# A change to a kernel

A Trainium2 kernel in raw Bass. Each change is traced through the code before it is run; then its result is given, and at the end why.

## The inputs

The reference program's inputs, by name, type and shape:

~~~text
x: float32 [12500, 128]
src: int32 [412500]
dst: int32 [412500]
edge_attr_64: float32 [412500, 64]
L0_gnn_W_in: float32 [128, 128]
L0_gnn_b_in: float32 [128]
L0_gnn_W_out: float32 [128, 128]
L0_gnn_b_out: float32 [128]
L0_gnn_w_ih: float32 [384, 256]
L0_gnn_w_hh: float32 [384, 128]
L0_gnn_b_ih: float32 [384]
L0_gnn_b_hh: float32 [384]
L1_gnn_W1: float32 [320, 128]
L1_gnn_b1: float32 [128]
L1_gnn_W2: float32 [128, 128]
L1_gnn_b2: float32 [128]
L1_gnn_Wa: float32 [64, 1]
L1_gnn_ba: float32 [1]
~~~

## The kernel

This version passes the check below. Parts that the changes do not touch are left out, as marked.

~~~python
import concourse.bass as bass
from concourse import mybir
import numpy as np
F32 = mybir.dt.float32
I32 = mybir.dt.int32
BF16 = mybir.dt.bfloat16
ALU = mybir.AluOpType
ACT = mybir.ActivationFunctionType
AXX = mybir.AxisListType.X
P = 128
N, D, E, BOND = 12500, 128, 412500, 64
NB = -(-N // P)
NPAD = NB * P
LAST = N - (NB - 1) * P
HU, HV = 13, 8
BK = HU * HV
TP = 125
TT = E // TP
assert TP * TT == E and BK >= NB
RING = 16
HALF = RING // 2
QUAD = 4
TURNS = -(-(E // P + NB) // RING)
SLOTS = TURNS * RING
assert SLOTS >= (E + NB * (P - 1)) // P
SG = 27
SCOLS = P * SG
assert SCOLS >= SLOTS + RING
HS = SLOTS // 2
SIDE = HS * P
A_TURNS, B_TURNS = 112, 110
S_TURNS = A_TURNS + B_TURNS
assert A_TURNS * RING >= (SIDE + NB * (P - 1)) // P
assert B_TURNS * RING >= (E - SIDE + 2 * NB * (P - 1)) // P
# ... lines 35 to 40 stand in the diff
PT = 10
PIECES = 3 * D
XW = PIECES // 2
IDS = BOND
XS = IDS + 2
REC = XS + D + 1
WIN = REC - BOND
# ... lines 48 to 56 left out
class Chain:
    def __init__(self, engine, sem):
        self.engine, self.sem, self.base, self.turn, self.per, self.n = engine, sem, 0, 0, 0, 0
    def loop(self, turn, per):
        self.turn, self.per, self.n = turn, per, 0
    def end(self, turns):
        assert self.n == self.per, (self.n, self.per)
        self.base += turns * self.per
        self.turn, self.per, self.n = 0, 0, 0
    def mark(self, instruction):
        instruction.then_inc(self.sem, 1)
        self.n += 1
        if self.per == 0:
            self.base += 1
            self.n = 0
            return self.base
        return self.n
    def wait(self, mark=None):
        if self.per == 0:
            self.engine.wait_ge(self.sem, self.base if mark is None else mark)
        else:
            mark = self.n if mark is None else mark
            self.engine.wait_ge(self.sem, self.turn * self.per + (self.base + mark))
    def link(self, instruction):
        self.mark(instruction)
        self.wait()
class Core:
    def __init__(self, nc, ins, out):
# ... lines 85 to 96 stand in the diff
        self.ones = sb("ones", [P, P], BF16)
        self.ones_f = sb("ones_f", [P, P])
        self.zeros_b = sb("zeros_b", [P, 2], BF16)
        self.iota_b = sb("iota_b", [P, P], BF16)
        self.p3 = sb("p3", [P, NB + 1, XW])
        self.p3_flat = self.p3[:, :, :].rearrange("p a b -> p (a b)")
        self.p3_b = self.p3_flat.bitcast(BF16).rearrange("p (b d) -> p b d", d=PIECES)
        self.acc = sb("acc", [P, NB + 1, D + 1])
        self.acc_flat = self.acc[:, :, :].rearrange("p a b -> p (a b)")
        self.ring = sb("ring", [P, RINGW])
        self.tab = sb("tab", [P, S_COLS], I32)
        self.blk_s = sb("blk_s", [P, S_COLS], BF16)
        self.blk_d = sb("blk_d", [P, SCOLS], BF16)
        self.run = sb("run", [P, 2 * (NB + 1)])
        self.small = sb("small", [P, 512])
        self.flag = sb("flag", [1, 1], I32)
        self.w = sb("w", [P, 4 * D + 3 * 3 * D + 3 * D])
        self.rows = sb("rows", [1, 3 * D + 3 * D + D])
        self.b2 = sb("b2", [P, D])
        self.ba = sb("ba", [P, 1])
        self.sum_out = self.p3_flat[:, 0:(NB + 1) * (D + 1)].rearrange("p (b d) -> p b d", d=D + 1)
        self.spare = self.p3_flat[:, (NB + 1) * (D + 1):(NB + 1) * XW]
        self.bank = [nc.alloc_psum_tensor(f"bank{n}", [P, 512], F32) for n in range(8)]
        self.iota_p = self.bank[7][:, 0:P]
        def dram(name, shape, dt=F32):
# ... lines 122 to 128 stand in the diff
        self.d_tables = (dram("dst_slot_starts", [1, SCOLS], I32), dram("dst_slot_blocks", [1, SCOLS], I32),
# ... lines 130 to 135 stand in the diff
        self.s_xpad = nc.alloc_semaphore("x_padded_out")
    def part(self, first, words):
        return self.ring[:, first:first + words]
    def sem(self, name):
        self.stage_sems.append(self.nc.alloc_semaphore(name))
        return self.stage_sems[-1]
    def sems(self, name, n):
        return [self.sem(f"{name}{k}") for k in range(n)]
# ... lines 144 to 147 left out
def load_constants_and_count(c):
    nc, ins = c.nc, c.ins
    s_const, s_w, s_ids, s_edge = c.sem("const_in"), c.sem("weights_in"), c.sem("ids_in"), c.sem("shift_in")
    s_fill, s_pads, s_pk = c.sem("fills"), c.sem("pads_out"), c.sem("pairs_made")
    s_dig, s_cnt, s_cntd, s_out = c.sem("digits_ready"), c.sem("digits_counted"), c.sem("counts_done"), c.sem("ids_out")
# ... lines 153 to 158 left out
    after = scratch[:, 7000:7000 + TT // 2].bitcast(BF16)
# ... lines 160 to 166 left out
    blank = c.part(0, REC)
# ... lines 168 to 174 left out
    with nc.Block() as block:
        @block.sync
        def _(sp):
            sp.dma_start(raw[:, 0, 0:TT], ins["src"].rearrange("(p t) -> p t", p=TP)).then_inc(s_ids, 16)
            sp.dma_start(raw[:, 1, 0:TT], ins["dst"].rearrange("(p t) -> p t", p=TP)).then_inc(s_ids, 16)
            sp.wait_ge(s_fill, 1)
            with nc.allow_non_contiguous_dma(reason="one id per partition"):
                sp.dma_start(raw[0:TP - 1, 1, TT:TT + 1],
                             ins["dst"].rearrange("(p t) -> p t", p=TP)[1:TP, 0:1]).then_inc(s_edge, 16)
# ... lines 184 to 190 stand in the diff
            for k in range(COPIES):
                sp.dma_start(bonds_out[k], bonds[k]).then_inc(c.s_copy[k], 16)
            sp.wait_ge(s_pk, 2)
            sp.dma_start(c.ids_d[0:E, :].rearrange("(p t) k -> p (t k)", p=TP),
                         pairs.rearrange("p t k -> p (t k)")).then_inc(s_out, 16)
            sp.wait_ge(s_cs, 1)
            sp.dma_start(c.cnt_dram[0:1, :].rearrange("o (u v) -> (o u) v", u=HU), cs).then_inc(s_out, 16)
            sp.wait_ge(s_out, 112)
        @block.scalar
        def _(act):
            act.dma_start(c.consts[:, :], ins["consts"]).then_inc(s_const, 16)
# ... lines 202 to 208 left out
            act.dma_start(c.b2[:, :], ins["b2"].to_broadcast([P, D])).then_inc(s_w, 16)
            act.dma_start(c.ba[:, :], ins["ba"].to_broadcast([P, 1])).then_inc(s_w, 16)
# ... lines 211 to 220 left out
        def _(dve):
# ... lines 222 to 237 left out
            with dve.Fori(0, HSTEPS // 2) as i:
                step.loop(i, 4)
                for n in range(2):
                    ids = raw[:, 1, bass.ds((2 * i + n) * HC, HC)]
# ... lines 242 to 259 left out
        def _(pe):
# ... lines 261 to 265 left out
            with pe.Fori(0, HSTEPS // 2) as i:
                for n in range(2):
                    pe.wait_ge(s_dig, 4 * i + 2 * n + 2)
                    for t in range(0, HC, CG):
                        last = nc.tensor.matmul(cross, us[n][:, t:t + CG, :].rearrange("p t d -> p (t d)"),
                                                vs[n][:, t:t + CG, :].rearrange("p t d -> p (t d)"),
                                                start=False, stop=False)
                    last.then_inc(s_cnt, 1)
            nc.tensor.matmul(cross, zero16[:, 0:1].to_broadcast([TP, CG * HU]),
                             zero16[:, 0:1].to_broadcast([TP, CG * HV]), start=False, stop=True).then_inc(s_cntd, 1)
            pe.wait_ge(s_cross, 1)
            for t in range(CG):
                last = nc.tensor.matmul(counts, c.ident[0:CG * HU, t * HU:(t + 1) * HU],
                                        cross_s[:, t * HV:(t + 1) * HV], start=(t == 0), stop=(t == CG - 1))
            last.then_inc(s_cntd, 1)
def make_slot_tables(c, jobs, label):
    nc = c.nc
    s_in, s_step, s_made, s_out = (c.sem(label + "_counts_in"), c.sem(label + "_steps"), c.sem(label + "_made"),
                                   c.sem(label + "_out"))
    cnt = c.small[:, 0:BK]
    tmp = c.small[:, BK:2 * BK]
    tiles_i = c.small[:, 2 * BK:3 * BK].bitcast(I32)
    tiles = c.small[:, 3 * BK:4 * BK]
    upto, zero, rest = c.part(0, BK), c.part(128, BK), c.part(256, BK)
# ... lines 290 to 296 stand in the diff
                sp.dma_start(cnt, c.cnt_dram[row:row + 1, :].to_broadcast([P, BK])).then_inc(s_in, 16)
                sp.wait_ge(s_made, 4 * k + 4)
                sp.dma_start(c.run_dram[row:row + 1, :], rest[0:1, :]).then_inc(s_out, 16)
                made = (c.part(576, sg).bitcast(I32), c.part(640, sg).bitcast(I32), c.part(512, sg).bitcast(BF16)[:, 0:sg])
                for table, values in zip(tables, made):
                    sp.dma_start(table[:, col:col + P * sg].rearrange("o (p s) -> (o p) s", p=P),
                                 values).then_inc(s_out, 16)
            sp.wait_ge(s_out, 64 * len(jobs))
        @block.vector
# ... lines 306 to 312 stand in the diff
                starts, blocks = c.part(576, sg).bitcast(I32), c.part(640, sg).bitcast(I32)
                nodes = c.part(512, sg).bitcast(BF16)[:, 0:sg]
# ... lines 315 to 331 stand in the diff
                step.link(nc.vector.tensor_tensor_scan(tiles, cnt, zero, 0.0, ALU.add, ALU.add))
# ... lines 333 to 341 stand in the diff
    nc = c.nc
    s_step, s_h, s_rank, s_pos = c.sem("sort_steps"), c.sem("sort_hot"), c.sem("sort_ranks"), c.sem("sort_positions")
    s_run, s_go, s_bond = c.sem("sort_run_in"), c.sem("sort_go"), c.sem("sort_bonds_in")
    s_sc, s_bsc = c.sems("sort_scattered", PT), c.sems("sort_bonds_scattered", PT)
    pairs = c.acc_flat[0:TP, 0:2 * TT].bitcast(I32).rearrange("p (t k) -> p t k", k=2)
    pair = c.small[0:TP, 0:2 * PT].bitcast(I32).rearrange("p (k b) -> p k b", k=PT)
    hi_i = c.small[0:TP, 32:33].bitcast(I32)
    hi = c.small[0:TP, 33:34]
# ... lines 350 to 353 left out
    tmp, junk = c.part(1000, NB)[0:TP, :], c.part(1200, NB)[0:TP, :]
# ... lines 355 to 358 left out
    with nc.Block() as block:
        @block.sync
        def _(sp):
            sp.dma_start(run, c.run_dram[0:1, 0:NB].to_broadcast([TP, NB])).then_inc(s_run, 16)
# ... lines 363 to 463 left out
def slot_values(c, engine, row, first, n):
    most = {S_STARTS: SIDE, D_STARTS: E}.get(row, NB)
    return c.nc.values_load_multi_w_load_instructions(
        c.tab[row:row + 1, bass.ds(first, n)], engines=(engine,), min_val=0, max_val=most,
        skip_runtime_bounds_check_because="make_slot_tables clamps them")[1]
def sum_in_first(c):
    nc = c.nc
    s_tab, s_ready, s_zero, s_step, s_go = (c.sem("p_tables"), c.sem("p_iota"), c.sem("p_zeroed"), c.sem("p_steps"),
                                            c.sem("p_go"))
    s_ids, s_g = c.sems("p_ids_in", RING), c.sems("p_gathered", RING)
    s_idx, s_hot, s_hist, s_agg, s_acc = (c.sem("p_index"), c.sem("p_hot"), c.sem("p_hist"), c.sem("p_summed"),
                                          c.sem("p_added"))
    s_counted, s_cnt, s_out = c.sem("p_counted"), c.sem("p_counts"), c.sem("p_counts_out")
    PAIRS, BANKS, W = RING // 2, 4, D + 1
    gath = c.part(0, RING * W).rearrange("p (k r) -> p k r", k=RING)
    top = RING * W
# ... lines 480 to 484 left out
    ids = [c.part(top + n * 4 * HALF, 4 * HALF).bitcast(I32).rearrange("p (s k j) -> p s k j", s=2, k=HALF) for n in range(2)]
# ... lines 486 to 489 left out
    idf = c.small[:, 0:32].rearrange("p (s k j) -> p s k j", s=2, k=HALF)
    lo = c.small[:, 32:48].rearrange("p (s k) -> p s k", s=2)
# ... lines 492 to 494 left out
    gidx = [c.small[:, 96 + 8 * g:104 + 8 * g].bitcast(I32) for g in range(2)]
    counts = [c.bank[4 + s][0:1, 0:QUAD * NB] for s in range(2)]
    with nc.Block() as block:
# ... lines 498 to 518 left out
        def _(dve):
# ... lines 520 to 549 left out
            with dve.Fori(0, HS // RING) as i:
                step.loop(i, 2 * 6)
                for g in range(2):
                    decode(i, 1 - g, ahead=g)
                    blocks = slot_values(c, mybir.EngineType.DVE, D_BLOCKS, i * RING + g * HALF, HALF)
                    for k in range(g * HALF, (g + 1) * HALF):
                        r, cols = k // 2, slice(k % 2 * W, (k % 2 + 1) * W)
                        if k % 2 == 0:
                            dve.wait_ge(s_agg, i * PAIRS + (PAIRS + r + 1))
                        to = c.acc[:, bass.ds(blocks[k % HALF], 1), :].rearrange("p o d -> p (o d)")
# ... lines 560 to 583 left out
        def _(pe):
# ... lines 585 to 597 left out
            with pe.Fori(0, HS // RING) as i:
                for r in range(PAIRS):
# ... lines 600 to 604 left out
                    for k in range(2 * r, 2 * r + 2):
                        pe.wait_ge(s_g[k], 16 * i + 16)
                        last = nc.tensor.matmul(c.bank[r % BANKS][:, k % 2 * W:(k % 2 + 1) * W], hot[:, k, :], gath[:, k, :],
                                                start=True, stop=True)
                    last.then_inc(s_agg, 1)
            for s in range(2):
                last = nc.tensor.matmul(counts[s], c.zeros_b[:, 0:1], c.zeros_b[:, 0:1].to_broadcast([P, QUAD * NB]),
                                        start=False, stop=True, skip_group_check=True)
            last.then_inc(s_counted, 1)
def sort_records(c):
    nc = c.nc
    s_tab, s_run, s_first, s_step = c.sem("r_tables"), c.sem("r_run_in"), c.sem("r_first"), c.sem("r_steps")
    s_ids, s_bond, s_sc = c.sems("r_ids_in", RING), c.sems("r_bonds_in", RING), c.sems("r_scattered", RING)
    s_idf, s_hot, s_t, s_tc = c.sem("r_ids_read"), c.sem("r_hot"), c.sem("r_turned"), c.sem("r_turned_copied")
    s_rank, s_read, s_x, s_xv, s_pos, s_go = (c.sem("r_ranks"), c.sem("r_ranks_read"), c.sem("r_x_done"),
# ... lines 620 to 622 left out
    top = RING * REC
    ids = c.part(top, 2 * RING).bitcast(I32).rearrange("p (k r) -> p k r", k=RING)
# ... lines 625 to 635 left out
    idf = [c.small[:, 16 * n:16 * n + 16].rearrange("p (k j) -> p k j", j=2) for n in range(2)]
    lo, hi, late = c.small[:, 32:40], c.small[:, 40:48], c.small[:, 48:56]
    hi_i = c.small[:, 56:64].bitcast(I32)
    posf = c.small[:, 64:80].rearrange("p (q j) -> p q j", j=QUAD)
    pos = c.small[:, 80:80 + RING].bitcast(I32)
    run = c.run[0:1, :].rearrange("p (s b) -> p s b", s=2)
    ranks = c.bank[0][:, 0:QUAD * BK1].rearrange("p (k b) -> p k b", k=QUAD)
    turned = [c.bank[1 + n][:, 0:QUAD * P // 2].bitcast(BF16).rearrange("p (k b) -> p k b", k=QUAD) for n in range(2)]
    found = [c.bank[3 + n][:, :].rearrange("p (k d) -> p k d", k=QUAD) for n in range(2)]
    with nc.Block() as block:
        @block.sync
# ... lines 647 to 655 stand in the diff
                for k, start in zip(range(g * HALF, (g + 1) * HALF), starts):
                    sp.dma_start(ids[:, k, :], c.ids_d[bass.ds(start, P), :]).then_inc(s_ids[k], 16)
            def load_bonds(i, g):
                starts = slot_values(c, mybir.EngineType.SP, D_STARTS, i * RING + g * HALF, HALF)
                for k, start in zip(range(g * HALF, (g + 1) * HALF), starts):
                    sp.wait_ge(s_sc[k], 16 * i)
                    sp.dma_start(rec[:, k, 0:BOND], c.bond_d[bass.ds(start, P), :]).then_inc(s_bond[k], 16)
            load_ids(0, 0)
            for part in range(SPARTS):
                for k in range(COPIES):
                    if part == 0 and k < 2 or k == part + 1:
                        sp.wait_ge(c.s_copy[k], 16)
                with sp.Fori(part * (TURNS // SPARTS), (part + 1) * (TURNS // SPARTS)) as i:
                    load_ids(i, 1)
# ... lines 670 to 676 stand in the diff
            nc.vector.memset(rec[:, :, REC - 1], 1.0).then_inc(s_first, 1)
            dve.wait_ge(s_first, 1)
            def decode(i, g, ahead=0):
                a, b = g * HALF, (g + 1) * HALF
                for k in range(a, b):
                    dve.wait_ge(s_ids[k], 16 * i + (16 * ahead + 16))
                dve.wait_ge(s_xv, i * (2 * QUADS) + (2 * QUADS * ahead + 2 * (2 * g)))
                step.mark(nc.vector.tensor_scalar(hi_i, ids[:, a:b, 0], 7, None, ALU.logical_shift_right))
                nc.vector.tensor_copy(idf[g], ids[:, a:b, :]).then_inc(s_idf, 1)
                dve.wait_ge(s_idf, i * 2 + (2 * ahead + g + 3))
# ... lines 687 to 689 left out
                nc.vector.tensor_tensor(hot[g], lo.unsqueeze(2).to_broadcast([P, HALF, P]),
                                        c.iota_p.unsqueeze(1).to_broadcast([P, HALF, P]), ALU.is_equal).then_inc(s_hot, 1)
                step.wait()
# ... lines 693 to 717 left out
        def _(pe):
# ... lines 719 to 730 left out
            def turn_hot(i, q):
                pe.wait_ge(s_hot, i * 4 + (2 * (q // 2) + 1))
                pe.wait_ge(s_tc, i * QUADS + (q + 1))
                for j in range(QUAD):
                    last = nc.tensor.transpose(turned[q % 2][:, j, :], hot[q // 2][:, QUAD * q % HALF + j, :], c.ident_b[:, :])
                last.then_inc(s_t, 1)
            def rank(i, q):
                pe.wait_ge(s_hot, i * 4 + (2 * (q // 2) + 2))
                for j in range(QUAD):
                    last = count(c.before, j, q)
# ... lines 741 to 749 left out
            def find(i, q):
                blocks = slot_values(c, mybir.EngineType.PE, D_BLOCKS, i * RING + QUAD * q, QUAD)
                pe.wait_ge(s_tc, i * QUADS + (q + 3))
                pe.wait_ge(s_xv, i * (2 * QUADS) + 2 * (q + 1))
                for j in range(QUAD):
                    x = c.p3_b[:, bass.ds(blocks[j], 1), :].rearrange("p o d -> p (o d)")
                    for n in (2, 1, 0):
                        last = nc.tensor.matmul(found[q % 2][:, j, :], hot_t[q % 2][:, j, :], x[:, n * D:(n + 1) * D],
# ... lines 758 to 771 left out
        def _(act):
# ... lines 773 to 776 left out
            with act.Fori(0, TURNS) as i:
                for q in range(QUADS):
# ... lines 779 to 783 left out
                    nc.scalar.copy(rec[:, ks, IDS:IDS + 2], idf[q // 2][:, QUAD * q % HALF:QUAD * q % HALF + QUAD, :]).then_inc(s_xv, 1)
# ... lines 785 to 787 left out
        def _(pool):
            pool.wait_ge(s_first, 1)
            for s in range(2):
                with pool.Fori(s * (TURNS // 2), (s + 1) * (TURNS // 2)) as i:
                    for q in range(QUADS):
                        pool.wait_ge(s_pos, i * QUADS + (q + 1))
                        pool.wait_ge(s_xv, i * (2 * QUADS) + (2 * q + 6))
                        pool.sem_inc(s_go, 1)
                        for k in range(QUAD * q, QUAD * (q + 1)):
                            pool.indirect_dma_start(
                                out=c.edges[s], out_offset=bass.IndirectOffsetOnAxis(ap=pos[:, k:k + 1], axis=0),
                                in_=rec[:, k, :], in_offset=None).then_inc(s_sc[k], 16)
            for k in range(RING):
                pool.wait_ge(s_sc[k], 16 * TURNS)
# ... lines 802 to 826 stand in the diff
            def load_ids(u, g):
# ... lines 828 to 855 stand in the diff
            nc.vector.memset(gath[:, :, D:W], 1.0).then_inc(s_zero, 1)
            nc.vector.memset(c.sum_out, 0.0).then_inc(s_zero, 1)
# ... lines 858 to 921 stand in the diff
            with pool.Fori(0, HS // RING) as i:
                for g in range(2):
                    pool.wait_ge(s_idx, i * 2 + (g + 3))
                    pool.wait_ge(s_agg_in, i * PAIRS + PAIRS // 2 * (g + 1))
                    pool.sem_inc(s_go, 1)
                    for k in range(g * HALF, (g + 1) * HALF):
                        pool.indirect_dma_start(
                            out=gath[:, k, 0:D], out_offset=None, in_=c.ins["x"],
                            in_offset=bass.IndirectOffsetOnAxis(ap=gidx[g][:, k % HALF:k % HALF + 1], axis=0),
                        ).then_inc(s_g[k], 16)
        @block.tensor
# ... lines 933 to 950 stand in the diff
                if r == 0:
                    pe.wait_ge(s_hot_in, u + 1)
                pe.wait_ge(s_acc_in, u * HALF + (2 * r + 2))
                for k in range(2 * r, 2 * r + 2):
                    pe.wait_ge(s_g[g * HALF + k], 16 * i + 16)
# ... lines 956 to 974 stand in the diff
    s_y, s_var, s_std, s_h, s_ht, s_htc = c.sem("n_y"), c.sem("n_var"), c.sem("n_std"), c.sem("n_h"), c.sem("n_ht"), c.sem("n_htc")
    s_pq, s_pc, s_qc, s_hout, s_qout = c.sem("n_pq"), c.sem("n_p_copied"), c.sem("n_q_copied"), c.sems("n_h_out", 2), c.sems("n_q_out", 2)
# ... lines 977 to 979 left out
    W = D + 1
    node_sum = c.sum_out
    nodes = c.acc[:, :, 0:D]
# ... lines 983 to 997 left out
    gates, cand = c.bank[2:4], c.bank[4:6]
    one = c.ones_f[0:1, 0:P]
    row = lambda n, width=D: c.rows[0:1, n * D:n * D + width]
# ... lines 1001 to 1006 stand in the diff
                sp.dma_start(col_out[:, 1:2], ins["b_out"]).then_inc(s_col, 16)
            def load(b, n):
                sp.wait_ge(s_y, b + 1)
                sp.dma_start(xs[n], c.x_pad[bass.ds(b * P, P), :]).then_inc(s_in[n], 16)
            with sp.Fori(0, NB // 2) as i:
                for n in range(2):
# ... lines 1013 to 1018 stand in the diff
            nc.vector.memset(col_in, 0.0).then_inc(s_zero, 1)
            nc.vector.memset(col_out, 0.0).then_inc(s_zero, 1)
# ... lines 1021 to 1029 left out
            nc.vector.tensor_copy(c.weight(W_IH1, 3 * D), c.bank[0][:, 0:3 * D]).then_inc(s_folded, 1)
            nc.vector.tensor_copy(c.weight(W_IH2, 3 * D), c.bank[1][:, 0:3 * D]).then_inc(s_folded, 1)
            nc.vector.tensor_copy(bias[:, 0:3 * D], c.bank[2][:, 0:3 * D]).then_inc(s_folded, 1)
            nc.vector.tensor_copy(bias[:, 3 * D:4 * D], c.bank[3][:, 0:D]).then_inc(s_folded, 1)
# ... lines 1034 to 1209 left out
def messages(c):
    nc = c.nc
    s_zero, s_step, s_go = c.sem("m_zeroed"), c.sem("m_steps"), c.sem("m_go")
    s_ld, s_g = c.sems("m_loaded", RING), c.sems("m_gathered", RING)
    s_idx, s_hot, s_t, s_tc, s_x = c.sem("m_index"), c.sem("m_onehot"), c.sem("m_transposed"), c.sem("m_t_copied"), c.sem("m_pre_done")
    s_pre, s_w, s_msg, s_agg, s_acc = c.sem("m_pre_added"), c.sem("m_weights"), c.sem("m_msg"), c.sem("m_sum_done"), c.sem("m_added")
    EW = BOND + 2
    top = RING * EW
# ... lines 1218 to 1228 left out
    lo = [c.small[:, 16 + 8 * g:24 + 8 * g] for g in range(2)]
    gidx = [c.small[:, 64 + 8 * g:72 + 8 * g].bitcast(I32) for g in range(2)]
    t_bank, b_bank, x_bank, sums = c.bank[0:2], c.bank[2:4], c.bank[4:6], c.bank[6:8]
    PAIRS, QUADS = RING // 2, RING // QUAD
# ... lines 1233 to 1401 left out
def finish(c):
    nc = c.nc
    s_go = c.sem("go5")
# ... lines 1405 to 1410 left out
    s_o, s_out = c.sem("f_norm"), c.sem("f_out")
# ... lines 1412 to 1418 left out
    with nc.Block() as block:
# ... lines 1420 to 1458 left out
        def _(dve):
# ... lines 1460 to 1487 left out
            with dve.Fori(0, NB) as i:
                y = nodes[:, bass.ds(i, 1), :].rearrange("p o d -> p (o d)")
                nc.vector.tensor_scalar(y, y, mv[:, bass.ds(i, 1), 0], rstd[:, bass.ds(i, 1)],
                                        ALU.subtract, ALU.mult).then_inc(s_o, 1)
# ... lines 1492 to 1499 left out
def kernel(x, src, dst, edge_attr_64, L0_gnn_W_in, L0_gnn_b_in, L0_gnn_W_out, L0_gnn_b_out, L0_gnn_w_ih,
           L0_gnn_w_hh, L0_gnn_b_ih, L0_gnn_b_hh, L1_gnn_W1, L1_gnn_b1, L1_gnn_W2, L1_gnn_b2, L1_gnn_Wa, L1_gnn_ba):
    import concourse.bacc as _bacc
    from concourse.bass_utils import run_bass_kernel_spmd as _run
    a = np.asarray
    t = lambda m: np.ascontiguousarray(a(m).T)
# ... lines 1506 to 1512 stand in the diff
        "w_hh": t(L0_gnn_w_hh), "W1a": W1[:D], "W1b": W1[D:2 * D], "W1c": W1[2 * D:], "W2": a(L1_gnn_W2),
        "Wa": a(L1_gnn_Wa), "b_in": a(L0_gnn_b_in)[:, None], "b_out": a(L0_gnn_b_out)[:, None],
        "b_ih": a(L0_gnn_b_ih)[None], "b_hh": a(L0_gnn_b_hh)[None], "b1": a(L1_gnn_b1)[None],
# ... lines 1516 to 1525 left out
~~~

## The check

Each version is built for the chip and then run in the instruction-level simulator with its race detector on. The run must end, and the outputs must be finite and agree with the reference within bounds. A version can fail by a data race, a semaphore race, a deadlock, NaN or inf, wrong values, a read of memory that it has not written, or a refusal by the build. The simulator fills memory that was never written with NaN and refuses most reads of bytes that still belong to an earlier tile.

## Change 1, to the kernel above

~~~diff
--- before.py
+++ after.py
@@ -35,6 +35,18 @@
 SG_S = A_TURNS * RING // P
 S_COLS = 2 * P * SG_S
 assert S_COLS >= S_TURNS * RING + RING
+QW = 4
+QUADROWS = QW * P
+QPS = 5
+QSTEPS = HS // HALF
+QSIDE = QSTEPS // 2 * QPS
+assert QSIDE >= (SIDE + NB * (QUADROWS - 1)) // QUADROWS
+assert QSIDE >= (E - SIDE + NB * (P - 1) + NB * (QUADROWS - 1)) // QUADROWS
+SG_Q = 5
+Q_COLS = QSIDE + P * SG_Q
+assert P * SG_Q >= QSIDE + QPS
+MIX = 16
+assert MIX >= HALF + QPS and (QSTEPS + 1) * MIX <= S_COLS
 HC, CG = 110, 5
 HSTEPS = TT // HC
 assert HSTEPS * HC == TT and HSTEPS % 2 == 0 and HC % CG == 0 and CG * HU <= P
@@ -85,12 +97,13 @@
         self.nc, self.ins, self.out = nc, ins, out
         def sb(name, shape, dt=F32):
             return nc.alloc_sbuf_tensor(name, shape, dt)
-        self.consts = sb("consts", [P, 3 * P + SG + SG_S])
+        self.consts = sb("consts", [P, 3 * P + SG + SG_S + SG_Q])
         self.iota = self.consts[:, 0:P]
         self.ident = self.consts[:, P:2 * P]
         self.before_f = self.consts[:, 2 * P:3 * P]
         self.slotno = self.consts[:, 3 * P:3 * P + SG]
         self.slotno_s = self.consts[:, 3 * P + SG:3 * P + SG + SG_S]
+        self.slotno_q = self.consts[:, 3 * P + SG + SG_S:3 * P + SG + SG_S + SG_Q]
         self.before = sb("before", [P, P], BF16)
         self.after = sb("after", [P, P], BF16)
         self.ident_b = sb("ident_b", [P, P], BF16)
@@ -122,7 +135,7 @@
             return nc.dram_tensor(name, shape, dt).ap()
         self.ids_d = dram("ids_by_dst", [E + P, 2], I32)
         self.bond_d = dram("bonds_by_dst", [E + P, BOND])
-        self.edges = [dram("edges_a", [SIDE + P, REC]), dram("edges_b", [SIDE + P, REC])]
+        self.edges = [dram("edges_a", [SIDE + QUADROWS, REC]), dram("edges_b", [SIDE + QUADROWS, REC])]
         self.x_pad = dram("x_padded", [NPAD, D])
         self.cnt_dram = dram("bucket_counts", [3, BK])
         self.run_dram = dram("bucket_starts", [3, BK])
@@ -130,6 +143,8 @@
                          dram("dst_slot_nodes", [1, SCOLS], BF16))
         self.s_tables = (dram("src_slot_starts", [1, S_COLS], I32), dram("src_slot_blocks", [1, S_COLS], I32),
                          dram("src_slot_nodes", [1, S_COLS], BF16))
+        self.q_tables = (dram("quad_starts", [1, Q_COLS], I32), dram("quad_blocks", [1, Q_COLS], I32),
+                         dram("quad_nodes", [1, Q_COLS], BF16))
         self.h_dram = dram("h_rows", [NPAD, D])
         self.q_dram = dram("q_rows", [NPAD, D])
         self.s_copy = [nc.alloc_semaphore(f"bonds_copied{k}") for k in range(COPIES)]
@@ -184,7 +199,8 @@
             sp.wait_ge(s_pads, 1)
             sp.dma_start(c.ids_d[E:E + P, :], pad_ids).then_inc(s_out, 16)
             for edges in c.edges:
-                sp.dma_start(edges[SIDE:SIDE + P, :], blank).then_inc(s_out, 16)
+                sp.dma_start(edges[SIDE:SIDE + QUADROWS, :].rearrange("(p k) r -> p k r", k=QW),
+                             blank.unsqueeze(1).to_broadcast([P, QW, REC])).then_inc(s_out, 16)
             sp.dma_start(c.bond_d[E:E + P, :], blank_x[:, 0:BOND]).then_inc(s_out, 16)
             sp.dma_start(c.x_pad[N:NPAD, :], blank_x[0:NPAD - N, :]).then_inc(s_out, 16)
             sp.dma_start(c.x_pad[0:N, :], ins["x"]).then_inc(c.s_xpad, 16)
@@ -290,7 +306,7 @@
     with nc.Block() as block:
         @block.sync
         def _(sp):
-            for k, (row, slotno, tables, col, limit) in enumerate(jobs):
+            for k, (row, slotno, tables, col, limit, shift_by) in enumerate(jobs):
                 sg = slotno.shape[1]
                 if k:
                     sp.wait_ge(s_made, 4 * k)
@@ -306,7 +322,7 @@
         def _(dve):
             step = Chain(dve, s_step)
             step.link(nc.vector.memset(zero, 0.0))
-            for k, (row, slotno, tables, col, limit) in enumerate(jobs):
+            for k, (row, slotno, tables, col, limit, shift_by) in enumerate(jobs):
                 sg = slotno.shape[1]
                 grid = c.part(1024, sg * BK).rearrange("p (s b) -> p s b", b=BK)
                 past, shift, start = (c.part(384 + n * SG, sg) for n in range(3))
@@ -315,17 +331,17 @@
                 dve.wait_ge(s_in, 16 * k + 16)
                 if k:
                     dve.wait_ge(s_out, 64 * k)
-                step.link(nc.vector.tensor_scalar(tiles_i, cnt, float(P - 1), None, ALU.add))
-                step.link(nc.vector.tensor_scalar(tiles_i, tiles_i, 7, None, ALU.logical_shift_right))
+                step.link(nc.vector.tensor_scalar(tiles_i, cnt, float((1 << shift_by) - 1), None, ALU.add))
+                step.link(nc.vector.tensor_scalar(tiles_i, tiles_i, shift_by, None, ALU.logical_shift_right))
                 step.link(nc.vector.tensor_copy(tiles, tiles_i))
                 step.link(nc.vector.tensor_tensor_scan(upto, tiles, zero, 0.0, ALU.add, ALU.add))
-                step.link(nc.vector.scalar_tensor_tensor(tmp, tiles, -float(P), cnt, ALU.mult, ALU.add))
+                step.link(nc.vector.scalar_tensor_tensor(tmp, tiles, -float(1 << shift_by), cnt, ALU.mult, ALU.add))
                 step.link(nc.vector.tensor_tensor(grid, upto.unsqueeze(1).to_broadcast([P, sg, BK]),
                                                   slotno.unsqueeze(2).to_broadcast([P, sg, BK]), ALU.is_le))
                 step.link(nc.vector.reduce_sum(past, grid, AXX))
                 step.link(nc.vector.tensor_tensor(grid, grid, tmp.unsqueeze(1).to_broadcast([P, sg, BK]), ALU.mult))
                 step.link(nc.vector.reduce_sum(shift, grid, AXX))
-                step.link(nc.vector.scalar_tensor_tensor(start, slotno, float(P), shift, ALU.mult, ALU.add))
+                step.link(nc.vector.scalar_tensor_tensor(start, slotno, float(1 << shift_by), shift, ALU.mult, ALU.add))
                 nc.vector.tensor_scalar(starts, start, float(limit), None, ALU.min).then_inc(s_made, 1)
                 nc.vector.tensor_scalar(blocks, past, float(NB), None, ALU.min).then_inc(s_made, 1)
                 nc.vector.tensor_scalar(nodes, past, float(NB), float(P), ALU.min, ALU.mult).then_inc(s_made, 1)
@@ -333,9 +349,10 @@
                 nc.vector.tensor_tensor(rest, tiles, cnt, ALU.subtract).then_inc(s_made, 1)
                 dve.wait_ge(s_made, 4 * k + 4)
 def make_dst_tables(c):
-    make_slot_tables(c, [(0, c.slotno, c.d_tables, 0, E)], "dst_tables")
+    make_slot_tables(c, [(0, c.slotno, c.d_tables, 0, E, 7)], "dst_tables")
 def make_src_tables(c):
-    make_slot_tables(c, [(1, c.slotno_s, c.s_tables, 0, SIDE), (2, c.slotno_s, c.s_tables, A_TURNS * RING, SIDE)],
+    make_slot_tables(c, [(1, c.slotno_s, c.s_tables, 0, SIDE, 7), (2, c.slotno_s, c.s_tables, A_TURNS * RING, SIDE, 7),
+                         (1, c.slotno_q, c.q_tables, 0, SIDE, 9), (2, c.slotno_q, c.q_tables, QSIDE, SIDE, 9)],
                      "src_tables")
 S_STARTS, S_BLOCKS, D_STARTS, D_BLOCKS = 0, 32, 64, 96
 def sort_by_dst(c):
@@ -647,9 +664,14 @@
         def _(sp):
             for s in range(2):
                 sp.dma_start(run[:, s, :], c.run_dram[1 + s:2 + s, 0:BK1]).then_inc(s_run, 16)
-            sp.dma_start(c.tab[S_STARTS:S_STARTS + 1, :], c.s_tables[0]).then_inc(s_tab, 16)
-            sp.dma_start(c.tab[S_BLOCKS:S_BLOCKS + 1, :], c.s_tables[1]).then_inc(s_tab, 16)
-            sp.dma_start(c.blk_s[:, :], c.s_tables[2].to_broadcast([P, S_COLS])).then_inc(s_tab, 16)
+            mixed = c.tab[S_BLOCKS:S_BLOCKS + 1, 0:(QSTEPS + 1) * MIX].rearrange("o (u m) -> o u m", m=MIX)
+            sp.dma_start(c.tab[S_STARTS:S_STARTS + 1, 0:Q_COLS], c.q_tables[0]).then_inc(s_tab, 16)
+            sp.dma_start(mixed[:, 0:QSTEPS, 0:HALF],
+                         c.d_tables[1][:, HS:2 * HS].rearrange("o (u k) -> o u k", k=HALF)).then_inc(s_tab, 16)
+            with nc.allow_non_contiguous_dma(reason="five of sixteen"):
+                sp.dma_start(mixed[:, 0:QSTEPS, HALF:HALF + QPS],
+                             c.q_tables[1][:, 0:QSTEPS * QPS].rearrange("o (u k) -> o u k", k=QPS)).then_inc(s_tab, 16)
+            sp.dma_start(c.blk_s[:, 0:Q_COLS], c.q_tables[2].to_broadcast([P, Q_COLS])).then_inc(s_tab, 16)
             def load_ids(i, g):
                 starts = slot_values(c, mybir.EngineType.SP, D_STARTS, i * RING + g * HALF, HALF)
                 sp.wait_ge(s_idf, i * 2 + (g + 1))
@@ -670,7 +692,7 @@
                     load_bonds(i, 0)
                     load_ids(i + 1, 0)
                     load_bonds(i, 1)
-            sp.wait_ge(s_tab, 48)
+            sp.wait_ge(s_tab, 64)
         @block.vector
         def _(dve):
             step = Chain(dve, s_step)
@@ -802,25 +824,25 @@
 def sum_rest(c):
     nc = c.nc
     s_zero, s_step, s_go = c.sem("s_zeroed"), c.sem("s_steps"), c.sem("s_go")
-    s_ids, s_win, s_g = c.sems("s_ids_in", RING), c.sems("s_windows_in", 2 * RING), c.sems("s_gathered", RING)
+    s_ids, s_win, s_g = c.sems("s_ids_in", 2), c.sems("s_windows_in", 4), c.sems("s_gathered", RING)
     s_idx, s_hot_in, s_hot_out = c.sem("s_index"), c.sem("s_hot_in"), c.sem("s_hot_out")
     s_agg_in, s_agg_out, s_acc_in, s_acc_out = (c.sem("s_in_summed"), c.sem("s_out_summed"), c.sem("s_in_added"),
                                                 c.sem("s_out_added"))
-    PAIRS, IN_BANKS, OUT_BANKS, W = RING // 2, 2, 4, D + 1
+    PAIRS, IN_BANKS, W = RING // 2, 2, D + 1
+    GROUPS = ((0, 3), (3, QPS))
     gath = c.part(0, RING * W).rearrange("p (k r) -> p k r", k=RING)
     top = RING * W
     hot_in = c.part(top, RING * P).rearrange("p (k b) -> p k b", k=RING)
     top += RING * P
-    hot_out = c.part(top, RING * P).rearrange("p (k b) -> p k b", k=RING)
-    top += RING * P
+    hot_out = c.part(top, QPS * QW * P).rearrange("p (k b) -> p k b", k=QPS * QW)
+    top += QPS * QW * P
     ids = c.part(top, 2 * RING).bitcast(I32).rearrange("p (k r) -> p k r", k=RING)
     assert top + 2 * RING <= RINGW
-    win = c.spare[:, 0:2 * RING * WIN].rearrange("p (k r) -> p k r", k=2 * RING)
-    idf = c.small[:, 0:2 * HALF].rearrange("p (k j) -> p k j", j=2)
-    lo_in, lo_out = c.small[:, 16:24], [c.small[:, 24 + 8 * h:32 + 8 * h] for h in range(2)]
+    win = c.spare[:, 0:2 * QPS * QW * WIN].rearrange("p (j k r) -> p j k r", j=2 * QPS, k=QW)
+    lo_in, lo_out = c.small[:, 16:24], c.small[:, 24:24 + QPS * QW]
     gidx = [c.small[:, 64 + 8 * g:72 + 8 * g].bitcast(I32) for g in range(2)]
     in_bank = [c.bank[n] for n in range(IN_BANKS)]
-    out_bank = [c.bank[IN_BANKS + n] for n in range(OUT_BANKS)]
+    out_bank = [c.bank[IN_BANKS + n][:, 0:W] for n in range(QPS)]
     with nc.Block() as block:
         @block.sync
         def _(sp):
@@ -828,28 +850,25 @@
                 starts = slot_values(c, mybir.EngineType.SP, D_STARTS, u * HALF + HS, HALF)
                 sp.wait_ge(s_idx, u + 1)
                 for k, start in zip(range(g * HALF, (g + 1) * HALF), starts):
-                    sp.dma_start(ids[:, k, :], c.ids_d[bass.ds(start, P), :]).then_inc(s_ids[k], 16)
-            def load_windows(i, g, edges):
-                for h in range(2):
-                    starts = slot_values(c, mybir.EngineType.SP, S_STARTS, (2 * i + g) * RING + h * HALF, HALF)
-                    for k, start in zip(range(h * HALF, (h + 1) * HALF), starts):
-                        if k % 2 == 0:
-                            sp.wait_ge(s_agg_out, (2 * i + g) * PAIRS + (k // 2 + 1))
-                        sp.dma_start(win[:, g * RING + k, :],
-                                     edges[bass.ds(start, P), IDS:REC]).then_inc(s_win[g * RING + k], 16)
+                    sp.dma_start(ids[:, k, :], c.ids_d[bass.ds(start, P), :]).then_inc(s_ids[g], 16)
+            def load_windows(u, g, edges):
+                starts = slot_values(c, mybir.EngineType.SP, S_STARTS, u * QPS, QPS)
+                for h, (a, b) in enumerate(GROUPS):
+                    for j in range(a, b):
+                        sp.wait_ge(s_agg_out, u * QPS + (j + 1))
+                        sp.dma_start(win[:, g * QPS + j, :, :],
+                                     edges[bass.ds(starts[j], QUADROWS), IDS:REC].rearrange("(p k) r -> p k r", k=QW)
+                                     ).then_inc(s_win[2 * g + h], 16)
             load_ids(0, 0)
             load_ids(1, 1)
-            for edges, first, last in ((c.edges[0], 0, A_TURNS // 2), (c.edges[1], A_TURNS // 2, HS // RING)):
-                with sp.Fori(first, last) as i:
+            for n, edges in enumerate(c.edges):
+                with sp.Fori(n * (QSTEPS // 4), (n + 1) * (QSTEPS // 4)) as i:
                     for g in range(2):
-                        load_windows(i, g, edges)
+                        load_windows(2 * i + g, g, edges)
                         load_ids(2 * i + (g + 2), g)
-            with sp.Fori(HS // RING, S_TURNS // 2) as i:
-                for g in range(2):
-                    load_windows(i, g, c.edges[1])
-            load_windows(S_TURNS // 2, 0, c.edges[1])
-            for k in range(RING):
-                sp.wait_ge(s_ids[k], 16 * (HS // RING + 1))
+            load_windows(QSTEPS, 0, c.edges[1])
+            for g in range(2):
+                sp.wait_ge(s_ids[g], 16 * HALF * (QSTEPS // 2 + 1))
         @block.vector
         def _(dve):
             step = Chain(dve, s_step)
@@ -858,64 +877,58 @@
             dve.wait_ge(s_zero, 2)
             def prepare_in(i, g, ahead=0):
                 a, b = g * HALF, (g + 1) * HALF
-                for k in range(a, b):
-                    dve.wait_ge(s_ids[k], 16 * i + (16 * ahead + 16))
-                step.link(nc.vector.tensor_copy(idf, ids[:, a:b, :]))
-                nc.vector.tensor_scalar(gidx[g], idf[:, :, 0], float(N - 1), None, ALU.min).then_inc(s_idx, 1)
+                dve.wait_ge(s_ids[g], i * (16 * HALF) + 16 * HALF * (ahead + 1))
+                nc.vector.tensor_scalar(gidx[g], ids[:, a:b, 0], N - 1, None, ALU.min).then_inc(s_idx, 1)
                 step.link(nc.vector.tensor_tensor(
-                    lo_in, idf[:, :, 1], c.blk_d[:, bass.ds(i * RING + (HS + RING * ahead + a), HALF)], ALU.subtract))
+                    lo_in, ids[:, a:b, 1], c.blk_d[:, bass.ds(i * RING + (HS + RING * ahead + a), HALF)], ALU.subtract))
                 nc.vector.tensor_tensor(hot_in[:, a:b, :], lo_in.unsqueeze(2).to_broadcast([P, HALF, P]),
                                         c.iota_p.unsqueeze(1).to_broadcast([P, HALF, P]), ALU.is_equal).then_inc(s_hot_in, 1)
             def prepare_out(i, g, h, ahead=0):
-                a, b = h * HALF, (h + 1) * HALF
-                for k in range(g * RING + a, g * RING + b):
-                    dve.wait_ge(s_win[k], 16 * i + (16 * ahead + 16))
+                a, b = GROUPS[h]
+                lo = lo_out[:, a * QW:b * QW]
+                dve.wait_ge(s_win[2 * g + h], i * (16 * (b - a)) + 16 * (b - a) * (ahead + 1))
                 step.link(nc.vector.tensor_tensor(
-                    lo_out[h], win[:, g * RING + a:g * RING + b, 0],
-                    c.blk_s[:, bass.ds((2 * i + (g + 2 * ahead)) * RING + a, HALF)], ALU.subtract))
-                nc.vector.tensor_tensor(hot_out[:, a:b, :], lo_out[h].unsqueeze(2).to_broadcast([P, HALF, P]),
-                                        c.iota_p.unsqueeze(1).to_broadcast([P, HALF, P]), ALU.is_equal).then_inc(s_hot_out, 1)
-            def add_in(u, k, block_of):
-                r, cols = k // 2, slice(k % 2 * W, (k % 2 + 1) * W)
-                if k % 2 == 0:
-                    dve.wait_ge(s_agg_in, u * (PAIRS // 2) + (PAIRS + r + 1))
-                to = c.acc[:, bass.ds(block_of, 1), :].rearrange("p o d -> p (o d)")
-                dve.wait_ge(s_acc_in, u * HALF + (k + 2 * IN_BANKS))
-                nc.vector.tensor_tensor(to, in_bank[r % IN_BANKS][:, cols], to, ALU.add).then_inc(s_acc_in, 1)
-            def add_out(u, k, block_of):
-                r, cols = k // 2, slice(k % 2 * W, (k % 2 + 1) * W)
-                if k % 2 == 0:
-                    dve.wait_ge(s_agg_out, u * PAIRS + (2 * PAIRS + r + 1))
-                to = c.sum_out[:, bass.ds(block_of, 1), :].rearrange("p o d -> p (o d)")
-                dve.wait_ge(s_acc_out, u * RING + (k + 2 * OUT_BANKS))
-                nc.vector.tensor_tensor(to, out_bank[r % OUT_BANKS][:, cols], to, ALU.add).then_inc(s_acc_out, 1)
-            def half_turn(i, g, h, blocks_in):
-                u = 2 * i + g
-                blocks_out = slot_values(c, mybir.EngineType.DVE, S_BLOCKS, u * RING + h * HALF, HALF)
-                for k in range(HALF):
-                    add_out(u, h * HALF + k, blocks_out[k])
-                    if blocks_in and k % 2:
-                        add_in(u, h * QUAD + k // 2, blocks_in[h * QUAD + k // 2])
-                prepare_out(i, 1 - g, h, ahead=g)
+                    lo.rearrange("p (j k) -> p j k", k=QW), win[:, g * QPS + a:g * QPS + b, :, 0],
+                    c.blk_s[:, bass.ds(i * (2 * QPS) + ((g + 2 * ahead) * QPS + a), b - a)]
+                    .unsqueeze(2).to_broadcast([P, b - a, QW]), ALU.subtract))
+                nc.vector.tensor_tensor(hot_out[:, a * QW:b * QW, :], lo.unsqueeze(2).to_broadcast([P, (b - a) * QW, P]),
+                                        c.iota_p.unsqueeze(1).to_broadcast([P, (b - a) * QW, P]),
+                                        ALU.is_equal).then_inc(s_hot_out, 1)
+            def add_in(u, r, blocks):
+                dve.wait_ge(s_agg_in, u * (PAIRS // 2) + (PAIRS + r + 1))
+                for k in range(2 * r, 2 * r + 2):
+                    to = c.acc[:, bass.ds(blocks[k], 1), :].rearrange("p o d -> p (o d)")
+                    dve.wait_ge(s_acc_in, u * HALF + (k + 2 * IN_BANKS))
+                    nc.vector.tensor_tensor(to, in_bank[r % IN_BANKS][:, k % 2 * W:(k % 2 + 1) * W], to,
+                                            ALU.add).then_inc(s_acc_in, 1)
+            def add_out(u, j, blocks):
+                dve.wait_ge(s_agg_out, u * QPS + (2 * QPS + j + 1))
+                to = c.sum_out[:, bass.ds(blocks[HALF + j], 1), :].rearrange("p o d -> p (o d)")
+                dve.wait_ge(s_acc_out, u * QPS + (j + QPS))
+                nc.vector.tensor_tensor(to, out_bank[j], to, ALU.add).then_inc(s_acc_out, 1)
             prepare_in(0, 0)
             for h in range(2):
                 prepare_out(0, 0, h)
-            with dve.Fori(0, HS // RING) as i:
-                step.loop(i, 2 * 4)
+            with dve.Fori(0, QSTEPS // 2) as i:
+                step.loop(i, 2 * 3)
                 for g in range(2):
+                    u = 2 * i + g
                     prepare_in(i, 1 - g, ahead=g)
-                    blocks_in = slot_values(c, mybir.EngineType.DVE, D_BLOCKS, (2 * i + g) * HALF + HS, HALF)
-                    for h in range(2):
-                        half_turn(i, g, h, blocks_in)
-            step.end(HS // RING)
-            with dve.Fori(HS // RING, S_TURNS // 2) as i:
-                step.loop(i - HS // RING, 2 * 2)
-                for g in range(2):
-                    for h in range(2):
-                        half_turn(i, g, h, None)
-            step.end(S_TURNS // 2 - HS // RING)
+                    blocks = slot_values(c, mybir.EngineType.DVE, S_BLOCKS, u * MIX, HALF + QPS)
+                    add_out(u, 0, blocks)
+                    add_in(u, 0, blocks)
+                    add_out(u, 1, blocks)
+                    add_out(u, 2, blocks)
+                    add_in(u, 1, blocks)
+                    prepare_out(i, 1 - g, 0, ahead=g)
+                    add_out(u, 3, blocks)
+                    add_in(u, 2, blocks)
+                    add_out(u, 4, blocks)
+                    add_in(u, 3, blocks)
+                    prepare_out(i, 1 - g, 1, ahead=g)
+            step.end(QSTEPS // 2)
             dve.wait_ge(s_acc_in, HS + 2 * IN_BANKS)
-            dve.wait_ge(s_acc_out, S_TURNS * RING + 2 * OUT_BANKS)
+            dve.wait_ge(s_acc_out, QSTEPS * QPS + QPS)
         @block.gpsimd
         def _(pool):
             pool.wait_ge(s_zero, 2)
@@ -933,18 +946,18 @@
         def _(pe):
             pe.sem_inc(s_idx, 2)
             pe.sem_inc(s_agg_in, PAIRS)
-            pe.sem_inc(s_agg_out, 2 * PAIRS)
+            pe.sem_inc(s_agg_out, 2 * QPS)
             pe.sem_inc(s_acc_in, 2 * IN_BANKS)
-            pe.sem_inc(s_acc_out, 2 * OUT_BANKS)
+            pe.sem_inc(s_acc_out, QPS)
             pe.wait_ge(s_zero, 2)
-            def sum_out(i, g, r):
-                u = 2 * i + g
-                if r % (PAIRS // 2) == 0:
-                    pe.wait_ge(s_hot_out, u * 2 + (r // (PAIRS // 2) + 1))
-                pe.wait_ge(s_acc_out, u * RING + (2 * r + 2))
-                for k in range(2 * r, 2 * r + 2):
-                    last = nc.tensor.matmul(out_bank[r % OUT_BANKS][:, k % 2 * W:(k % 2 + 1) * W], hot_out[:, k, :],
-                                            win[:, g * RING + k, 2:2 + W], start=True, stop=True)
+            def sum_out(u, g, j):
+                for h, (a, b) in enumerate(GROUPS):
+                    if j == a:
+                        pe.wait_ge(s_hot_out, u * 2 + (h + 1))
+                pe.wait_ge(s_acc_out, u * QPS + (j + 1))
+                for k in range(QW):
+                    last = nc.tensor.matmul(out_bank[j], hot_out[:, j * QW + k, :], win[:, g * QPS + j, k, 2:2 + W],
+                                            start=(k == 0), stop=(k == QW - 1))
                 last.then_inc(s_agg_out, 1)
             def sum_in(i, g, r):
                 u = 2 * i + g
@@ -956,19 +969,21 @@
                     last = nc.tensor.matmul(in_bank[r % IN_BANKS][:, k % 2 * W:(k % 2 + 1) * W], hot_in[:, g * HALF + k, :],
                                             gath[:, g * HALF + k, :], start=True, stop=True)
                 last.then_inc(s_agg_in, 1)
-            with pe.Fori(0, HS // RING) as i:
+            with pe.Fori(0, QSTEPS // 2) as i:
                 for g in range(2):
-                    for r in range(PAIRS):
-                        sum_out(i, g, r)
-                        if r % 2:
-                            sum_in(i, g, r // 2)
-            with pe.Fori(HS // RING, S_TURNS // 2) as i:
-                for g in range(2):
-                    for r in range(PAIRS):
-                        sum_out(i, g, r)
+                    u = 2 * i + g
+                    sum_out(u, g, 0)
+                    sum_in(i, g, 0)
+                    sum_out(u, g, 1)
+                    sum_out(u, g, 2)
+                    sum_in(i, g, 1)
+                    sum_out(u, g, 3)
+                    sum_in(i, g, 2)
+                    sum_out(u, g, 4)
+                    sum_in(i, g, 3)
 def node_update(c):
     nc, ins = c.nc, c.ins
-    s_go = c.sem("go3")
+    s_go, s_tab = c.sem("go3"), c.sem("n_tables")
     s_in, s_step, s_m, s_t, s_tc = c.sems("n_in", 2), c.sem("n_steps"), c.sem("n_means"), c.sem("n_transposed"), c.sem("n_copied")
     s_zero, s_col, s_fold, s_folded = c.sem("n_zeroed"), c.sem("n_bias_in"), c.sem("n_folds"), c.sem("n_folds_copied")
     s_gate, s_sig, s_pre, s_tanh = c.sem("n_gates"), c.sem("n_sig"), c.sem("n_pre"), c.sem("n_tanh")
@@ -1001,6 +1016,9 @@
     with nc.Block() as block:
         @block.sync
         def _(sp):
+            sp.dma_start(c.tab[S_STARTS:S_STARTS + 1, :], c.s_tables[0]).then_inc(s_tab, 16)
+            sp.dma_start(c.tab[S_BLOCKS:S_BLOCKS + 1, :], c.s_tables[1]).then_inc(s_tab, 16)
+            sp.dma_start(c.blk_s[:, :], c.s_tables[2].to_broadcast([P, S_COLS])).then_inc(s_tab, 16)
             sp.wait_ge(s_zero, 6)
             with nc.allow_non_contiguous_dma(reason="one value per partition"):
                 sp.dma_start(col_in[:, 0:1], ins["b_in"]).then_inc(s_col, 16)
@@ -1013,6 +1031,7 @@
                     load(2 * i + n, n)
             sp.wait_ge(s_y, NB + 1)
             sp.dma_start(xs[0], c.x_pad[0:P, :]).then_inc(s_in[0], 16)
+            sp.wait_ge(s_tab, 48)
         @block.vector
         def _(dve):
             step = Chain(dve, s_step)
@@ -1506,7 +1525,8 @@
     w_ih, W1 = a(L0_gnn_w_ih), a(L1_gnn_W1)
     k = np.arange(P)
     consts = np.concatenate([np.broadcast_to(k, (P, P)), np.eye(P), k[:, None] < k[None, :],
-                             np.arange(SCOLS).reshape(P, SG), np.arange(P * SG_S).reshape(P, SG_S)], axis=1).astype(np.float32)
+                             np.arange(SCOLS).reshape(P, SG), np.arange(P * SG_S).reshape(P, SG_S),
+                             np.arange(P * SG_Q).reshape(P, SG_Q)], axis=1).astype(np.float32)
     arrays = {
         "consts": consts, "x": a(x), "src": a(src), "dst": a(dst), "bond": a(edge_attr_64),
         "W_in": a(L0_gnn_W_in), "W_out": a(L0_gnn_W_out), "w_ih1": t(w_ih[:, :D]), "w_ih2": t(w_ih[:, D:]),
~~~

### Trace

1. Hunks in diff order.
 - Constants: `QW`, `QUADROWS`, `QPS`, `QSTEPS`, `QSIDE`, `SG_Q`, `Q_COLS`, `MIX`.
 - `consts` is wider by `SG_Q`, with a new view `slotno_q`.
 - `edges` has 512 pad rows per side, and there are new DRAM `q_tables`.
 - Pad write: `blank` broadcast four times per partition.
 - `make_slot_tables`: `shift_by` replaces 7/P, and two more jobs run in `make_src_tables`.
 - `sort_records`: `tab` and `blk_s` are loaded from the quad tables, and the `s_tab` wait becomes 64.
 - `sum_rest`: new semaphores `s_ids` (2) and `s_win` (4), `hot_out` of 20 tiles, `win` of 10 quads, out banks 2 to 6, `idf` dropped, new loops on SP, DVE and PE.
 - `node_update`: reloads `tab` and `blk_s` from `s_tables` on a new semaphore `s_tab`.
 - Host: `consts` gains `arange(640)`.

2. Constants. NB = 98, HS = 1664, SIDE = 212992, QSTEPS = 208, QSIDE = 520. Side A needs (212992 + 98·511)//512 = 513. Side B needs (199508 + 12446 + 50078)//512 = 511. Both are at most 520. Q_COLS = 520 + 640 = 1160, and 640 ≥ 525. MIX 16 ≥ 13, and 209·16 = 3344 ≤ 3584. Every printed assert holds.

3. Quad tables. Do jobs 2 and 3 collide, since they write columns 0..639 and 520..1159? In job 3, DVE waits `s_out` 64·3 before computing, and SP sends the tables only after `s_made` 16, so the second write is ordered after the first. The rewritten `run_dram` rows come from `rest`, which is cumsum(cnt) − cnt and does not depend on `shift_by`: the values are the same. `tmp` uses −512 with the ceil-512 `tiles`, so `start` is slot·512 plus the correction, clamped to SIDE. The last read ends at SIDE + 512, the new size of `edges`.

4. Pad rows. The destination is [128, 4, 195] and the source `blank.unsqueeze(1)` is broadcast to the same shape. Two DMAs give two increments as before, so the 112 total stands. A quad that runs past its side's last record reads rows of `edges` below SIDE. Whether the scatter's positions reach all of those lies in the unprinted part of `sort_records`. Old tiles crossed the same edge by up to 127 rows and the new ones cross by up to 511, so this stays unresolved here.

5. `tab` in `sort_records`. `d_tables[1][:, HS:2*HS]` is 1664 = 208·8, and `q_tables[1][:, 0:1040]` is 208·5. Columns 13..15 of each sixteen stay unwritten, and DVE reads `u * MIX` for 13 values with u = 0..207, so it touches written words only. Starts are read at u·5, with last u = 208: columns 1040..1044, written by job 3. Four DMAs make 64. `node_update` restores all three tables and waits 48, before `messages` uses them.

6. Space. `win` takes 2·5·4·131 = 5240 words of `spare`, which has 99·63 = 6237. The ring in `sum_rest` reaches 2064 + 2048 + 2560 + 32 = 6704 words, 512 more than before. `RINGW` is in a left-out line and an assert guards it, so it cannot be settled here. `lo_out` is small[24:44], clear of `gidx` at 64.

7. Out path. PE presets `s_agg_out` 10 and `s_acc_out` 5. At u = 0, j = 0, SP waits 1, PE waits `s_acc_out` 1, and DVE waits `s_agg_out` 11: satisfied by the first sum. At u = 1, j = 0, PE waits 6, which is the add of step 0's bank 2. At u = 207, j = 4, DVE waits 1035 + 10 + 5 = 1050 = 10 + 208·5. Each j owns one bank of 2..6. Four matmuls accumulate there with `start` at k = 0 only, and DVE reads after the fourth's increment, so the bank rule of the Trainium skill's PSUM page is met. `prepare_out` h = 0 rewrites tiles 0..11 after `add_out(u, 2)` and h = 1 after `add_out(u, 4)`; PE has finished with those tiles.

8. Window semaphores. Group 0 gets three DMAs, 48 per load, and DVE waits 48·i + 48·(ahead + 1). A reload needs the sum of step u − 2, which followed DVE's wait on that load, so different loads cannot mix. `s_ids[g]` gets 8·16 = 128 per load; the last total is 128·105, from 1 + 104 loads. The counts match.

9. In path and deadlock. PE's order out0, in0, out1, out2, in1, out3, in2, out4, in3 matches DVE's adds. PE's `sum_in` r = 2 waits `s_acc_in` 8u + 6, which is preset 4 plus 8u plus the two adds of r = 0. DVE makes those before waiting for r = 2. SP's `load_windows(u + 1)` needs step u − 1's sums, while DVE is in step u. `prepare_in` and two `prepare_out` give three links per g, matching `2 * 3`. No cycle appears.

10. Operands. `gidx` is now a direct min on int32, and `lo_in` reads int32 beside bf16 with fp32 out. The VectorE page of the Trainium skill says integer operands are converted and exact below 2^24, so ids up to about 12544 are exact.

11. Who may overwrite `ids`? Previously `tensor_copy(idf, ids[:, a:b, :])` was linked first, both consumers read `idf`, and `s_idx` came after that copy. So `s_idx` implied `ids` had been read entirely. Now the order is:
 `nc.vector.tensor_scalar(gidx[g], ids[:, a:b, 0], N - 1, None, ALU.min).then_inc(s_idx, 1)`
 `step.link(nc.vector.tensor_tensor(lo_in, ids[:, a:b, 1], ...))`
 The increment belongs to the first reader; the second reader follows it.

12. First trip. `s_idx` is preset to 2. `prepare_in(0, 0)` raises it to 3 when the `gidx` instruction completes. SP runs `load_windows(0, 0)`, whose waits 1..5 are met by the preset 10, then `load_ids(2, 0)`: `sp.wait_ge(s_idx, u + 1)` is 3. It passes, and eight DMAs write `ids[:, 0:8, :]`, both columns. The `lo_in` instruction still reads `ids[:, 0:8, 1]` for step 0. Is there another order between them?

13. Candidates. `step.link` increments `s_step`, which SP never waits on. `s_hot_in` is waited on by PE only. SP's remaining wait in its loops is `s_agg_out`. Before `load_ids(u + 2)`, `load_windows(u)` needs at most 5u + 5, meaning sums through step u − 2. Those sums follow `prepare_out` of step u − 2, not `prepare_in` of step u. Middle trip u = 100: SP needs `s_idx` 103, raised by `gidx` of step 100, and `s_agg_out` 505, sums through step 98. Neither follows the `lo_in` read of step 100. Last trip u = 207: `load_ids(209, 1)` has the same gap.

14. Could DVE's queue order save it? It orders `lo_in` behind `gidx`, the wrong side: the write is released by `gidx`. DMA latency makes late landing likely, but nothing orders the pair. `prepare_in(u + 2)` waits for the new ids, which protects only the next read. So this is an unordered read and DMA write of the same SBUF bytes on every trip.

15. Weighing. Tables, counts, banks and the loop order close. Unprinted `RINGW` and the tail rows below SIDE remain small risks. The moved `s_idx` increment leaves the `lo_in` read of `ids` open against `load_ids` from the first pass on, independent of schedule, and a race detector should report it. The forecast is a data race on `ids` in `sum_rest`.

Verdict before the run: it fails with a data race (chance of passing: 14 in 100).

### Result

The version failed with a data race.

~~~text
RaceCondition: Single-core race (core 0)
WRITE(ring) without proper synchronization with prior op READ(ring) which is DVE instruction #14608, but this WRITE is only synchronized with DVE instructions through #14607. The current op is SDMA packets on HWDGE queue of SP (qSPDynamicHW) engines 0,1,2,3,4,5,6,7,8,9,10,11,12,13,14,15 (#10088 on engine 0).
Prior Instruction I-5705 : DVE TensorTensor out=[dt.float32@small_set+16:[[512, 128], [1, 8]]] in=[dt.int32@ring_set+6673:[[8800, 128], [2, 8]], dt.bfloat16@blk_d_set+1664:[[3456, 128], [1, 8]]] op=AluOpType.subtract  update:S[s_steps]++1
Current Instruction I-5187 :  SP DMACopy out=[dt.int32@ring_set+6672:[[8800, 128], [1, 2]], R64[SP_bcreg0_lo:SP_bcreg0_hi]] in=[dt.int32@ids_by_dst_set:R[SP_tmp_5185][[2, 128], [1, 2]], R64[SP_bcreg0_lo:SP_bcreg0_hi]] queue=qSPDynamicHW mode=Copy oob_is_err=True cce_op=AluOpType.bypass single_packet=False ant_dge_precooked=True  update:S[s_ids_in0]+=16
~~~

## Trying a fix

Steps 11 and 12 found it. The prior read, `small`+16 from `ring`+6673, is the `lo_in` subtraction, #14608; `blk_d`+1664 (`HS`) fits `prepare_in(0, 0)`. The write at `ring`+6672 on `s_ids_in0` is `load_ids`, released by #14607, the `gidx` instruction. `s_idx` must follow both reads.

~~~diff
--- before.py
+++ after.py
@@ -879,7 +879,7 @@
                 a, b = g * HALF, (g + 1) * HALF
                 dve.wait_ge(s_ids[g], i * (16 * HALF) + 16 * HALF * (ahead + 1))
-                nc.vector.tensor_scalar(gidx[g], ids[:, a:b, 0], N - 1, None, ALU.min).then_inc(s_idx, 1)
                 step.link(nc.vector.tensor_tensor(
                     lo_in, ids[:, a:b, 1], c.blk_d[:, bass.ds(i * RING + (HS + RING * ahead + a), HALF)], ALU.subtract))
+                nc.vector.tensor_scalar(gidx[g], ids[:, a:b, 0], N - 1, None, ALU.min).then_inc(s_idx, 1)
                 nc.vector.tensor_tensor(hot_in[:, a:b, :], lo_in.unsqueeze(2).to_broadcast([P, HALF, P]),
                                         c.iota_p.unsqueeze(1).to_broadcast([P, HALF, P]), ALU.is_equal).then_inc(s_hot_in, 1)
~~~

DVE now waits for the linked `lo_in` read before it issues `gidx`, so `s_idx` covers both reads of `ids` for SP and still announces `gidx` to Pool. Every count stays, three links per `g` included, and the link needs nothing from SP or Pool, so no new cycle appears. The `ring` row of 8800 words holds the 6704 used. Left are faults the early stop may have hidden, such as the rows read past a side's last record. Chance of passing: 83 in 100.

The patched version passed the check.

The pass bears out that `s_idx` rose too early; the patched version was not run on a chip. The patch cures the fault and keeps the direct `ids` reads. Pool's gather is now released only after the `lo_in` read too. "`s_idx` must follow both reads" is too strong: `load_ids` could also wait in SP's loop for `s_hot_in`, whose instruction follows the linked `lo_in`.

## Why change 1 failed

The rule comes from the code and the race report: an increment on a compute instruction covers that engine's compute work up to its instruction, not a later one on the queue. In the passing kernel the linked `step.link(nc.vector.tensor_copy(idf, ids[:, a:b, :]))` read both columns before `s_idx` rose.

On a chip (not run) nothing orders the pair either. HWDGE's first byte takes about 0.6 µs, so the short read would likely win, by timing alone; harm is unclear.

The trace in hindsight. Steps 11 to 13 decided the case and hold. The last trip also recounts: `load_ids(209, 1)` waits for 210 = 2 + 208.

Steps 4 and 6 rested on left-out lines. The printed row width settles that the ring of step 6 fits. The rows below `SIDE` caused no failure in the patched version, within this check only. Step 14's "DMA latency makes late landing likely" was an estimate, rightly not used as an order.

To carry over. When a staging copy is removed and several instructions read the DMA buffer directly, check that the refill is ordered after every one of those readers, through one semaphore or several, and not only after the first.
